# A change to a kernel

A Trainium2 kernel in raw Bass. Each change is traced through the code before it is run; then its result is given, and at the end why.

## The inputs

The reference program's inputs, by name, type and shape:

~~~text
L0_attn_x: float32 [4, 1024, 512]
L0_attn_conv_w: float32 [512, 1, 4]
L0_attn_conv_b: float32 [512]
L0_attn_xproj_w: float32 [160, 512]
L0_attn_dtproj_w: float32 [512, 128]
L0_attn_dtproj_b: float32 [512]
L0_attn_A_log: float32 [512, 16]
L0_attn_D_skip: float32 [512]
L0_ffn_Wg1: float32 [8, 512]
L0_ffn_Wg2: float32 [8, 8]
L0_ffn_Wup: float32 [8, 256, 512]
L0_ffn_bup: float32 [8, 256]
L0_ffn_Wdown: float32 [8, 512, 256]
L0_ffn_bdown: float32 [8, 512]
L0_c: float32 [4, 512]
L0_wmod: float32 [512, 3072]
~~~

## The kernel

This version passes the check below. Parts that the changes do not touch are left out, as marked.

~~~python
import concourse.bass as bass
from concourse import mybir
from contextlib import ExitStack
# ... lines 4 to 9 stand in the diff
    EPS = 1e-5
    ctx = ExitStack()
    with ctx:
        def sb(name, shape, dt=f32):
# ... lines 14 to 25 stand in the diff
        H2H = sb("H2H", [128, 4, FT], f32r)
        H2L = sb("H2L", [128, 4, FT], f32r)
        WUH = sb("WUH", [128, 4, 2048], f32r)
        WUL = sb("WUL", [128, 4, 2048], f32r)
        WD = sb("WD", [128, NM, D])
# ... lines 31 to 38 stand in the diff
        BUPH = sb("BUPH", [128, NM])
        AN = sb("AN", [128, 4, NS])
        CTX = sb("CTX", [128, 4, 4])
        SC = sb("SC", [128, 4, 4])
        MOD = sb("MOD", [128, 5, 4, 4])
        MT1 = sb("MT1", [128, 16])
        MT2 = sb("MT2", [128, 16])
        DGA = sb("DGA", [128, 4, 4])
        WG1 = sb("WG1", [128, 4, NE])
        WG2 = sb("WG2", [NE, NE])
        BDN = sb("BDN", [NE, D])
        ID = sb("ID", [128, 128])
        ONE = sb("ONE", [128, 1])
        MH = sb("MH", [128, 4])
        IO = sb("IO", [128, NE])
# ... lines 54 to 63 stand in the diff
        IX = sb("IX", [128, 2, NE], u32)
        IXF = sb("IXF", [128, 2, NE])
        DM = sb("DM", [128, 2])
        PE1 = sb("PE1", [128, 2])
        P1 = sb("P1", [128, 2])
        P2 = sb("P2", [128, 2])
        S1 = sb("S1", [128, 2, NE])
        S2 = sb("S2", [128, 2, NE])
        STT = sb("STT", [NE, FT])
        banks = [ctx.enter_context(nc.psum_tensor(f"pb{i}", [128, 512], f32)) for i in range(8)]
        DA, HT, RB = banks[0:3], banks[3:5], banks[5:8]
        bscr = nc.dram_tensor("bscr", [NC, NS, CT], f32).ap()
        sscr = nc.dram_tensor("sscr", [2 * NC, NE, FT], f32).ap()
        gscr = nc.dram_tensor("gscr", [4, D], f32).ap()
        sems = {e: ctx.enter_context(nc.semaphore(f"s_{e}")) for e in ("pe", "act", "dve", "pool")}
        queue = {e: [] for e in ("pe", "act", "dve", "pool", "sp")}
        count = {}
        tick = {}
        def after(e, names):
            for name in names:
                s, v = tick[name]
                queue[e].append(lambda eng, s=s, v=v: eng.wait_ge(s, v))
        def op(e, name, fn, *names):
            after(e, names)
            count[e] = count.get(e, 0) + 1
            tick[name] = (sems[e], count[e])
            queue[e].append(lambda eng: fn(eng).then_inc(sems[e], 1))
        def dma(sem, name, dst, src, *names):
            after("sp", names)
            if sem not in sems:
                sems[sem] = ctx.enter_context(nc.semaphore(f"s_{sem}"))
# ... lines 95 to 110 stand in the diff
            for k, (l, r) in enumerate(pairs):
                if k < n - 1:
                    queue["pe"].append(lambda eng, l=l, r=r, k=k: eng.matmul(bank, l, r, start=k == 0, stop=False))
                else:
                    op("pe", name, lambda eng: eng.matmul(bank, l, r, start=n == 1, stop=True))
        def tp(dst, src, name, *names):
            k = src.shape[0]
            op("pe", name, lambda eng: eng.transpose(dst, src, ID[0:k, 0:k]), *names)
        op("pool", "id0", lambda e: e.memset(ID[:], 0.0))
        op("pool", "id", lambda e: e.affine_select(out=ID[:], in_=ID[:], compare_op=ALU.not_equal, fill=1.0, base=0,
                                                   pattern=[[-1, 128]], channel_multiplier=1), "id0")
        op("pool", "one", lambda e: e.memset(ONE[:], 1.0))
        op("pool", "mh", lambda e: e.memset(MH[:], -0.5))
        op("pool", "io", lambda e: e.iota(IO[:], pattern=[[1, NE]], base=0, channel_multiplier=0,
                                          allow_small_or_imprecise_dtypes=True))
        x_v = x.rearrange("(c j p) d -> c p j d", p=128, j=4)
        dma("c", "ctx", CTX[:], ct)
# ... lines 128 to 135 stand in the diff
                dma("c3", "alog", AN[:], alog)
                dma("c4", "xp", XP[:], xpT.rearrange("(k p) e -> p k e", p=128))
                dma("c5", "dtp", DTP[:], dtT)
        dma("c6", "wg1", WG1[:], wg1T.rearrange("(k p) e -> p k e", p=128))
        dma("c7", "wg2", WG2[:], wg2T)
        dma("c8", "bup", BUP[:], bup)
        dma("c9", "bdn", BDN[:], bdn)
        op("act", "sc0", lambda e: e.activation(SC[:], CTX[:], ACT.Tanh, scale=0.5), "ctx")
        op("dve", "sc1", lambda e: e.scalar_tensor_tensor(out=SC[:], in0=SC[:], scalar=1.0, in1=CTX[:], op0=ALU.add,
                                                          op1=ALU.mult), "sc0", "ctx")
        op("dve", "sc", lambda e: e.tensor_scalar(SC[:], SC[:], 0.5, None, ALU.mult), "sc1")
        op("act", "an0", lambda e: e.activation(AN[:], AN[:], ACT.Exp), "alog")
        op("dve", "an", lambda e: e.tensor_scalar(AN[:], AN[:], -1.0, None, ALU.mult), "an0")
        op("dve", "buph", lambda e: e.tensor_scalar(BUPH[:], BUP[:], 0.5, None, ALU.mult), "bup")
        def clamp(src, dst, tmp, name, *names):
            op("dve", name + "a", lambda e: e.tensor_scalar(tmp, src, 0.0, 2.0, ALU.is_ge, ALU.mult), *names)
            op("dve", name + "b", lambda e: e.tensor_scalar(tmp, tmp, -1.0, None, ALU.add), name + "a")
            op("dve", name + "c", lambda e: e.tensor_tensor(dst, src, tmp, ALU.mult), name + "b")
            op("dve", name, lambda e: e.scalar_tensor_tensor(out=dst, in0=dst, scalar=0.25, in1=tmp, op0=ALU.max,
                                                             op1=ALU.mult), name + "c")
        for g in range(5):
            i, bank, free = take()
            for dt in range(4):
                mm(bank[:, dt * 4:dt * 4 + 4], ("modp", g, dt),
                   [(where[g][:, k, dt * 128:dt * 128 + 128], SC[:, k, :]) for k in range(4)],
                   ("wm", g), "sc", *free)
                free = ()
            dst = MOD[:, g].rearrange("p d b -> p (d b)")
            if g in (1, 4):
                op("dve", ("mod", g), lambda e, d=dst, b=bank: e.tensor_scalar(d, b[:, 0:16], 1.0, None, ALU.add),
                   ("modp", g, 3))
            elif g == 2:
                op("dve", ("mod0", g), lambda e, b=bank: e.tensor_copy(MT1[:], b[:, 0:16]), ("modp", g, 3))
                clamp(MT1[:], dst, MT2[:], "ga", ("mod0", g))
                tick[("mod", g)] = tick["ga"]
            else:
                op("dve", ("mod", g), lambda e, d=dst, b=bank: e.tensor_copy(d, b[:, 0:16]), ("modp", g, 3))
            give(i, ("mod", g) if g != 2 else ("mod0", g))
        op("dve", "dga", lambda e: e.tensor_tensor(DGA[:], MOD[:, 2], PV[:, :, 6:7].to_broadcast([128, 4, 4]),
# ... lines 175 to 181 stand in the diff
        dma("gs", "gs", gscr, GR0, "gb")
        def gbload(b):
            w = () if b < 2 else (("to", 4 * (b - 1) - 1, 1),)
            dma(f"gb{b % 2}", ("gb", b), GB[:, b % 2], gscr[b:b + 1, :].to_broadcast([128, D]), "gs", *w)
        gbload(0)
        gbload(1)
        def SA(g, dt, c):
            return MOD[:, g, dt, c // 2:c // 2 + 1]
        def PVc(dt, k):
            return PV[:, dt, k:k + 1]
        dma("wd", "wd", WD[:], wdT.rearrange("(m p) o -> p m o", p=128),
            ("modp", 0, 3), ("modp", 1, 3), ("modp", 2, 3), ("modp", 3, 3))
        def weights():
            th = []
            GV = G[:, 0:4096].rearrange("p (s n) -> p s n", s=2)
            wu_v = wupT.rearrange("(k p) n -> k p n", p=128)
# ... lines 198 to 256 stand in the diff
                       ("A", c, "xn", j), *free)
                    free = ()
            def ev(dt):
# ... lines 260 to 271 stand in the diff
            def conv(dt, k):
# ... lines 273 to 306 stand in the diff
                    CTM[:, a], bank[:, 0:128].rearrange("p (j n) -> p j n", j=4)[:, :, 16:32], ACT.Copy), ("A", c, "ct", 3),
                   *(() if c < 2 else (("acc", c - 2, NS - 1, 3),)))
# ... lines 309 to 341 stand in the diff
                    op("act", ("A", c, "ln", dt), lambda e, dt=dt: e.activation(XN[:, dt], XN[:, dt], ACT.Ln,
                                                                                bias=ONE[:, 0:1]),
                       ("A", c, "ex", dt), "one")
            th.append((4, ln))
            def fin(dt):
# ... lines 347 to 360 stand in the diff
                th.append((1, lambda dt=dt: fin2(dt)))
            return th
        htn = [0]
        htlast = [None, None]
        br_next = [0]
        def want_br(N):
            while br_next[0] <= min(N, NC * NS - 1):
                M = br_next[0]
                c, n = divmod(M, NS)
                if ("bw", c) not in tick or (M >= 2 and ("dbu", *divmod(M - 2, NS), 3) not in tick):
                    return
                w = () if M < 2 else (("dbu", *divmod(M - 2, NS), 3),)
# ... lines 373 to 385 stand in the diff
        def add_term(c, n, j, k):
            acc = ACC[:, c % 2, j]
            s = 1.0 if n < 0 else CTM[:, c % 2, j, n:n + 1]
# ... lines 389 to 441 stand in the diff
        def part_f(c, s):
            th = []
            F = ("F", c, s)
            cs = 2 * c + s
            j0 = 2 * s
# ... lines 447 to 459 stand in the diff
            def tr(dt):
                i, bank, free = take()
                box[dt] = (i, bank)
                for j in range(2):
                    tp(bank[:, j * 128:j * 128 + 128], XN2[:, j, dt * 128:dt * 128 + 128], (*F, "tr", dt, j),
                       (*F, "xn", j), *free)
                    free = ()
            def ev(dt):
                i, bank = box[dt]
                op("act", (*F, "h", dt), lambda e: e.activation(H2F[:, dt], bank[:, 0:FT], ACT.Identity,
                                                                scale=SA(4, dt, c), bias=SA(3, dt, c)),
                   (*F, "tr", dt, 1), ("mod", 4), ("mod", 3), *gfree[0])
                give(i, (*F, "h", dt))
            th.append((.3, lambda: tr(0)))
            for dt in range(4):
                if dt < 3:
                    th.append((.3, lambda dt=dt: tr(dt + 1)))
                th.append((.2, lambda dt=dt: ev(dt)))
            def split():
                pv = () if cs == 0 else (("up", cs - 1, NM - 1),)
                op("dve", (*F, "hh"), lambda e: e.tensor_copy(H2H[:], H2F), (*F, "h", 3), *pv)
                op("pool", (*F, "hl"), lambda e: e.tensor_tensor(H2L[:], H2F, H2H[:].bitcast(f32), ALU.subtract),
                   (*F, "hh"), *pv)
            def r1():
                i, bank, free = take()
                mm(bank[0:NE, 0:FT], (*F, "g1"), [(WG1[:, k], H2F[:, k]) for k in range(4)], "wg1", (*F, "h", 3),
                   *free)
                op("act", (*F, "tg"), lambda e: e.activation(TG, bank[0:NE, 0:FT], ACT.Tanh), (*F, "g1"),
                   *((("fin", cs - 1, 1),) if cs else ()))
                give(i, (*F, "tg"))
            def r2():
                i, bank, free = take()
                for j in range(2):
                    mm(bank[:, j * 8:j * 8 + 8], (*F, "g2", j), [(TG[:, j * 128:j * 128 + 128], WG2[:])], "wg2",
                       (*F, "tg"), *free)
                    free = ()
                op("dve", (*F, "lg"), lambda e: e.tensor_copy(LG[:].rearrange("p j e -> p (j e)"), bank[:, 0:16]),
                   (*F, "g2", 1))
                give(i, (*F, "lg"))
            def r3():
# ... lines 500 to 507 left out
                op("act", (*F, "e1"), lambda e: e.activation(PE1[:], DM[:], ACT.Exp), (*F, "dm"))
            def r4():
                op("dve", (*F, "p0"), lambda e: e.tensor_scalar(P1[:], PE1[:], 1.0, None, ALU.add), (*F, "e1"))
                op("dve", (*F, "p1"), lambda e: e.reciprocal(P1[:], P1[:]), (*F, "p0"))
                op("dve", (*F, "p2"), lambda e: e.tensor_tensor(P2[:], PE1[:], P1[:], ALU.mult), (*F, "p1"))
                for j in range(2):
                    op("dve", (*F, "s1", j), lambda e, j=j: e.tensor_scalar(
                        S1[:, j], IO[:], IXF[:, j, 0:1], P1[:, j:j + 1], ALU.is_equal, ALU.mult), (*F, "p1"),
                       (*F, "ixf"), "io")
                    op("dve", (*F, "s2", j), lambda e, j=j: e.tensor_scalar(
                        S2[:, j], IO[:], IXF[:, j, 1:2], P2[:, j:j + 1], ALU.is_equal, ALU.mult), (*F, "p2"))
                op("dve", (*F, "s"), lambda e: e.tensor_tensor(S1[:], S1[:], S2[:], ALU.add), (*F, "s2", 1),
                   (*F, "s1", 1))
            def r5():
                i, bank, free = take()
                for j in range(2):
                    tp(bank[0:NE, j * 128:j * 128 + 128], S1[:, j], (*F, "st", j), (*F, "s"), *free)
                    free = ()
                pv = () if cs == 0 else (("sw", cs - 1), ("down", cs - 1, 1))
                op("act", (*F, "stt"), lambda e: e.activation(STT[:], bank[0:NE, 0:FT], ACT.Copy), (*F, "st", 1),
                   *pv)
                give(i, (*F, "stt"))
                dma("sw", ("sw", cs), sscr[cs], STT[:], (*F, "stt"))
                for e in range(2):
                    srload(e)
            def srload(e):
                w = (("ys", cs, 2 * (e - 2) + 1),) if e >= 2 else (() if cs == 0 else (("ys", cs - 1, 2 * e + 13),))
                dma(f"sr{e % 2}", ("sr", cs, e), SR[:, e % 2], sscr[cs, e:e + 1, :].to_broadcast([128, FT]),
                    ("sw", cs), *w)
            th.append((.3, split))
            th.append((1.6, r1))
            th.append((.3, r2))
            th.append((.3, r3))
            th.append((.3, r4))
            th.append((.3, r5))
            def up(m):
                i, bank, free = take()
                box["u", m] = (i, bank)
                sl = slice(m * 128, m * 128 + 128)
                pairs = []
                for k in range(4):
                    pairs += [(WUH[:, k, sl], H2H[:, k]), (WUH[:, k, sl], H2L[:, k]), (WUL[:, k, sl], H2H[:, k])]
                mm(bank[:, 0:FT], ("up", cs, m), pairs, (*F, "hh"), (*F, "hl"), ("wlo", 3), *free)
            def act1(m):
# ... lines 552 to 558 stand in the diff
                    out=YS[:, m % 2], in0=bank[:, 0:FT], scalar=BUP[:, m:m + 1], in1=SR[:, (m // 2) % 2],
                    op0=ALU.add, op1=ALU.mult), ("th", cs, m), ("sr", cs, m // 2), *w)
                give(i, ("th", cs, m), ("ys", cs, m))
                if m % 2 and m // 2 + 2 < NE:
                    srload(m // 2 + 2)
            def act2(m):
                op("act", ("t1", cs, m), lambda e: e.activation(TH[:, m % 2], TH[:, m % 2], ACT.Copy, scale=0.5,
                                                                bias=0.5), ("th", cs, m))
                op("pool", ("g", cs, m), lambda e: e.tensor_tensor(GG[:, m], TH[:, m % 2], YS[:, m % 2], ALU.mult),
                   ("t1", cs, m), ("ys", cs, m), (*F, "g1"), (*F, "hl"), (*F, "tr", 3, 1))
            for m in range(NM + 2):
                def step(m=m):
                    if m == 0 and c % 2 == 0 and s == 0 and 0 < c // 2 < 3:
                        gbload(c // 2 + 1)
                    if m < NM:
                        up(m)
                    if 1 <= m <= NM:
                        act1(m - 1)
                    if m >= 2:
                        act2(m - 2)
                th.append((1.3, step))
            def down(j, h):
                if h == 0:
                    i, bank, free = take()
                    box["d", j] = (i, bank)
                    after("pe", ("bdn", (*F, "stt"), *free))
                    queue["pe"].append(lambda eng: eng.matmul(bank[:], STT[:, j * 128:j * 128 + 128], BDN[:],
                                                              start=True, stop=False))
                i, bank = box["d", j]
                after("pe", (("g", cs, 4 * h + 3), "wd"))
                for m in range(4 * h, 4 * h + 4):
                    l, r = GG[:, m, j * 128:j * 128 + 128], WD[:, m]
                    if m < NM - 1:
                        queue["pe"].append(lambda eng, l=l, r=r: eng.matmul(bank[:], l, r, start=False, stop=False))
                    else:
                        op("pe", ("down", cs, j), lambda eng, l=l, r=r: eng.matmul(bank[:], l, r, start=False,
                                                                                   stop=True))
            def post(j):
                i, bank = box["d", j]
                w = (("g", cs, NM - 1),) if j == 0 else (("fin", cs, 0),)
                op("dve", ("to", cs, j), lambda e: e.tensor_tensor(TO, bank[:], GB[:, (c // 2) % 2], ALU.mult),
                   ("down", cs, j), ("gb", c // 2), *w)
                give(i, ("to", cs, j))
                acc = ACC[:, c % 2, j0 + j]
                op("pool", ("fin", cs, j), lambda e: e.tensor_tensor(acc, acc, TO, ALU.add), ("to", cs, j))
                r0 = c * CT + (j0 + j) * 128
                dma(f"o{j0 + j}", ("out", c, j0 + j), out[r0:r0 + 128, :], acc, ("fin", cs, j))
            for j in range(2):
                for h in range(4):
                    th.append((3.4, lambda j=j, h=h: down(j, h)))
                    if j == 1 and h == 1:
                        th.append((.1, lambda: post(0)))
            def last():
                post(1)
                gfree[0] = (("down", cs, 1),)
            th.append((.1, last))
# ... lines 615 to 631 stand in the diff
            for c in (NC - 1,):
                after("sp", (("out", c, j),))
        after("sp", (("bw", NC - 1), ("sw", 2 * NC - 1)))
        block = ctx.enter_context(nc.Block())
        @block.sync
        def _(eng):
            for f in queue["sp"]:
                f(eng)
        @block.gpsimd
        def _(eng):
            for f in queue["pool"]:
                f(eng)
        @block.scalar
        def _(eng):
            for f in queue["act"]:
                f(eng)
        @block.vector
        def _(eng):
            for f in queue["dve"]:
                f(eng)
        @block.tensor
        def _(eng):
            for f in queue["pe"]:
                f(eng)
def kernel(L0_attn_x, L0_attn_conv_w, L0_attn_conv_b, L0_attn_xproj_w, L0_attn_dtproj_w, L0_attn_dtproj_b,
           L0_attn_A_log, L0_attn_D_skip, L0_ffn_Wg1, L0_ffn_Wg2, L0_ffn_Wup, L0_ffn_bup, L0_ffn_Wdown,
           L0_ffn_bdown, L0_c, L0_wmod):
    import numpy as np
    import concourse.bacc as bacc
    from concourse.bass_utils import run_bass_kernel_spmd
    def col(a):
        return np.asarray(a).reshape(4, 128, -1).transpose(1, 0, 2)
    pvec = np.concatenate([col(np.asarray(L0_attn_conv_w).reshape(512, 4)), col(L0_attn_conv_b),
                           col(L0_attn_dtproj_b), col(L0_attn_D_skip)], axis=2)
    ins = {
        "x": np.asarray(L0_attn_x).reshape(T, D),
        "pvec": pvec,
        "alog": col(L0_attn_A_log),
        "ct": col(np.asarray(L0_c).T),
# ... lines 671 to 686 left out
    args.append(nc.dram_tensor("out_0", (T, D), mybir.dt.float32, kind="ExternalOutput").ap())
# ... lines 688 to 690 left out
~~~

## The check

Each version is built for the chip and then run in the instruction-level simulator with its race detector on. The run must end, and the outputs must be finite and agree with the reference within bounds. A version can fail by a data race, a semaphore race, a deadlock, NaN or inf, wrong values, a read of memory that it has not written, or a refusal by the build. The simulator fills memory that was never written with NaN and refuses most reads of bytes that still belong to an earlier tile. The race detector takes semaphore waits and drains, with what follows from them, as order. Queue order serves between TensorE's matmuls and transposes, except in the row-tile case below; on another engine it does not order a compute instruction's write after an earlier compute instruction's read, whatever the distance. It also counts as data races, when nothing orders them, two engines on one PSUM bank and 32-partition quadrant, reads included; two matmuls from different row tiles of one tiling mode into one bank and quadrant; and two Pool instructions in which different Q7 cores both read or both write the same 16 partitions, the cores being counted from each operand's start partition. A wait on an engine's compute instruction covers its earlier compute instructions. Most reads of SBUF or PSUM bytes last written under another tensor's name are refused, padding included.

## Change 1, to the kernel above

~~~diff
--- before.py
+++ after.py
@@ -4,6 +4,7 @@
 T, D, NS, NC = 4096, 512, 16, 8
 CT, FT = 512, 256
 NE, NM = 8, 16
+AHEAD, F_END, A_END = 2, 0.97, 0.9
 def adaln_kernel(nc, x, pvec, alog, ct, wmod, xpT, dtT, wg1T, wg2T, wupT, bup, wdT, bdn, out):
     f32, f32r, u32 = mybir.dt.float32, mybir.dt.float32r, mybir.dt.uint32
     ALU, ACT = mybir.AluOpType, mybir.ActivationFunctionType
@@ -14,12 +15,13 @@
             return ctx.enter_context(nc.sbuf_tensor(name, shape, dt))
         ACC = sb("ACC", [128, 2, 4, D])
         U = sb("U", [128, 4, CT])
-        DEL = sb("DEL", [128, 2, 4, CT])
+        DELP = sb("DELP", [128, 2, 4, CT + 3])
+        DEL = DELP[:, :, :, 3:CT + 3]
         DU = sb("DU", [128, 2, 4, CT])
         BR = sb("BR", [128, 2, CT])
         DB = sb("DB", [128, 3, CT])
         H = sb("H", [128, 2, 4, CT])
-        G = sb("G", [128, 4112])
+        G = sb("G", [128, 4096])
         TH = sb("TH", [128, 2, FT])
         YS = sb("YS", [128, 2, FT])
         SR = sb("SR", [128, 2, FT])
@@ -31,8 +33,6 @@
         GB = sb("GB", [128, 2, D])
         XP = sb("XP", [128, 4, 160])
         DTP = sb("DTP", [128, D])
-        DTT = TH[:].rearrange("p s t -> p (s t)")
-        BCT = DTT
         TO = YS[:].rearrange("p s t -> p (s t)")
         PV = sb("PV", [128, 4, 7])
         BUP = sb("BUP", [128, NM])
@@ -54,10 +54,8 @@
         CTM = sb("CTM", [128, 2, 4, NS])
         ST = sb("ST", [128, NS, 4])
         HC = sb("HC", [128, 4, 3])
-        BS = sb("BS", [128, 4, 6])
-        MV = sb("MV", [128, 4, 2])
-        RS = sb("RS", [128, 4])
-        NMR = sb("NMR", [128, 4])
+        NA = [sb(f"NA{i}", [128, 4, k]) for i, k in enumerate((6, 2, 1, 1))]
+        NF = [sb(f"NF{i}", [128, 2, k]) for i, k in enumerate((6, 2, 1, 1))]
         TG = YS[0:NE, 0, :]
         LG = sb("LG", [128, 2, NE])
         MX = sb("MX", [128, 2, NE])
@@ -95,16 +93,18 @@
             count[sem] = count.get(sem, 0) + 16
             tick[name] = (sems[sem], count[sem])
             queue["sp"].append(lambda eng: eng.dma_start(dst, src).then_inc(sems[sem], 16))
-        ring = {"at": 0, "held": [None] * 3}
-        def take():
-            i = ring["at"] % 3
-            ring["at"] += 1
-            last = ring["held"][i]
-            ring["held"][i] = "open"
+        held = [None] * 3
+        turn = [0]
+        def take(i=None):
+            if i is None:
+                i = 1 + turn[0] % 2
+                turn[0] += 1
+            last = held[i]
+            held[i] = "open"
             assert last != "open"
             return i, RB[i], () if last is None else last
         def give(i, *names):
-            ring["held"][i] = names
+            held[i] = names
         def mm(bank, name, pairs, *names):
             after("pe", names)
             n = len(pairs)
@@ -128,8 +128,9 @@
         dma("c2", "pv", PV[:], pvec)
         wm_v = wmod.rearrange("(k p) (g n) -> g p k n", p=128, g=6)
         WDv = WD[:].rearrange("p (g k) d -> p g k d", g=4)
-        where = [WDv[:, 0], WDv[:, 1], WDv[:, 2], WDv[:, 3], DEL[:, 1], DU[:, 1]]
-        dma("x", ("x", 0), ACC[:, 0], x_v[0])
+        where = [WDv[:, 0], WDv[:, 1], WDv[:, 2], WDv[:, 3], DEL[:, 1], G[:, 0:2048].rearrange("p (k n) -> p k n", k=4)]
+        dma("x", ("x", 0), DU[:, 0], x_v[0])
+        dma("xa", ("xa", 0), ACC[:, 0], x_v[0])
         for g in range(6):
             dma(f"wm{g}", ("wm", g), where[g], wm_v[g])
             if g == 2:
@@ -175,7 +176,7 @@
                                                    ALU.mult), "ga", "pv")
         i, bank, free = take()
         mm(bank[0:4, :], "gbp", [(SC[:, k, :], where[5][:, k, :]) for k in range(4)], ("wm", 5), "sc", *free)
-        GR0, GR1 = G[0:4, 0:D], G[0:4, D:2 * D]
+        GR0, GR1 = G[0:4, 2048:2048 + D], G[0:4, 2048 + D:2048 + 2 * D]
         op("dve", "gb0", lambda e: e.tensor_copy(GR0, bank[0:4, :]), "gbp")
         give(i, "gb0")
         clamp(GR0, GR0, GR1, "gb", "gb0")
@@ -198,59 +199,60 @@
             def quarter(k):
                 s = k % 2
                 w = () if k < 2 else (("wlo", k - 2),)
-                dma(f"wu{s}", ("wu", k), GV[:, s], wu_v[k], *w, ("del", 0, 3), ("A", 0, "u", 3, 0))
+                dma(f"wu{s}", ("wu", k), GV[:, s], wu_v[k], *w, "gs")
                 op("act", ("whi", k), lambda e: e.activation(WUH[:, k], GV[:, s], ACT.Copy), ("wu", k))
                 op("pool", ("wlo", k), lambda e: e.tensor_tensor(WUL[:, k], GV[:, s], WUH[:, k].bitcast(f32),
                                                                  ALU.subtract), ("whi", k), ("wu", k))
             for k in range(4):
                 th.append((4, lambda k=k: quarter(k)))
             return th
-        HM = G[:, 2048:4108].rearrange("p (d t) -> p d t", d=4)
-        XN = G[:, 0:2048].rearrange("p (j d) -> p j d", j=4)
-        def norm_stats(key, tiles, free):
+        def norm_stats(key, tiles, free, BS, MV, RS, NMR):
             n = len(tiles)
             for j, (ap, w) in enumerate(tiles):
                 op("dve", (key, "bs", j), lambda e, j=j, ap=ap: e.bn_stats(BS[:, j], ap), w, *free)
             for j in range(n):
                 op("dve", (key, "mv", j), lambda e, j=j: e.bn_aggr(MV[:, j], BS[:, j]), (key, "bs", j))
             def second():
-                op("pool", (key, "r0"), lambda e: e.tensor_scalar(RS[:, 0:n], MV[:, 0:n, 1], EPS, None, ALU.add),
+                op("pool", (key, "r0"), lambda e: e.tensor_scalar(RS[:, 0:n, 0], MV[:, 0:n, 1], EPS, None, ALU.add),
                    (key, "mv", n - 1))
-                op("pool", (key, "rs"), lambda e: e.tensor_tensor(RS[:, 0:n], RS[:, 0:n], MH[:, 0:n], ALU.pow),
+                op("pool", (key, "rs"), lambda e: e.tensor_tensor(RS[:, 0:n, 0], RS[:, 0:n, 0], MH[:, 0:n], ALU.pow),
                    (key, "r0"))
-                op("pool", (key, "n0"), lambda e: e.tensor_tensor(NMR[:, 0:n], MV[:, 0:n, 0], RS[:, 0:n], ALU.mult),
+                op("pool", (key, "n0"), lambda e: e.tensor_tensor(NMR[:, 0:n, 0], MV[:, 0:n, 0], RS[:, 0:n, 0], ALU.mult),
                    (key, "rs"))
-                op("pool", (key, "nm"), lambda e: e.tensor_scalar(NMR[:, 0:n], NMR[:, 0:n], -1.0, 1.0, ALU.mult,
+                op("pool", (key, "nm"), lambda e: e.tensor_scalar(NMR[:, 0:n, 0], NMR[:, 0:n, 0], -1.0, 1.0, ALU.mult,
                                                                   ALU.mult), (key, "n0"))
             return second
-        prev_norm = [()]
-        gfree = [("gs",)]
+        gfree = [()]
         def part_a(c):
             th = []
             a = c % 2
-            acc = ACC[:, a]
+            HM, XN = DELP[:, a], DU[:, a]
+            DTT, BCT = XN[:, 3], XN[0:32, 2]
+            old = () if c < 2 else (("da", c - 2, NS - 1, 3), ("dbu", c - 2, NS - 1, 3))
+            if c == 1:
+                old = (("modp", 4, 3),)
             if c > 0:
-                th.append((.1, lambda: dma("x", ("x", c), acc, x_v[c], *[("out", c - 2, j) for j in range(4) if c >= 2])))
+                th.append((.1, lambda: dma("x", ("x", c), XN, x_v[c], *old)))
             box = {}
             def stats():
-                box["2"] = norm_stats(("A", c), [(acc[:, j], ("x", c)) for j in range(4)], prev_norm[0])
-                prev_norm[0] = (("A", c, "xn", 3),)
+                box["2"] = norm_stats(("A", c), [(XN[:, j], ("x", c)) for j in range(4)],
+                                      (("A", c - 1, "xn", 3),) if c else (), *NA)
             th.append((1, stats))
             th.append((.1, lambda: box["2"]()))
             def xn(j):
-                op("act", ("A", c, "xn", j), lambda e: e.activation(XN[:, j], acc[:, j], ACT.Identity,
-                                                                    scale=RS[:, j:j + 1], bias=NMR[:, j:j + 1]),
-                   (("A", c), "nm"), *gfree[0])
+                op("act", ("A", c, "xn", j), lambda e: e.activation(XN[:, j], XN[:, j], ACT.Identity,
+                                                                    scale=NA[2][:, j], bias=NA[3][:, j]),
+                   (("A", c), "nm"))
             for j in range(4):
                 th.append((.3, lambda j=j: xn(j)))
             def pad():
                 if c % 2:
-                    op("pool", ("pad", c), lambda e: e.tensor_copy(HM[:, :, 0:3], HC[:]), ("hc", c - 1), *gfree[0])
+                    op("pool", ("pad", c), lambda e: e.tensor_copy(HM[:, :, 0:3], HC[:]), ("hc", c - 1), *old)
                 else:
-                    op("pool", ("pad", c), lambda e: e.memset(HM[:, :, 0:3], 0.0), *gfree[0])
+                    op("pool", ("pad", c), lambda e: e.memset(HM[:, :, 0:3], 0.0), *old)
             th.append((.1, pad))
             def tr(dt):
-                i, bank, free = take()
+                i, bank, free = take(0)
                 box[dt] = (i, bank)
                 for j in range(4):
                     tp(bank[:, j * 128:j * 128 + 128], XN[:, j, dt * 128:dt * 128 + 128], ("A", c, "tr", dt, j),
@@ -260,12 +262,12 @@
                 i, bank = box[dt]
                 op("act", ("A", c, "hm", dt), lambda e: e.activation(HM[:, dt, 3:515], bank[:], ACT.Identity,
                                                                      scale=SA(1, dt, c), bias=SA(0, dt, c)),
-                   ("A", c, "tr", dt, 3), ("mod", 1), ("mod", 0), *gfree[0])
+                   ("A", c, "tr", dt, 3), ("mod", 1), ("mod", 0), *old)
                 give(i, ("A", c, "hm", dt))
                 if dt == 3 and c % 2 == 0:
                     op("pool", ("hc", c), lambda e: e.tensor_copy(HC[:], HM[:, :, 512:515]), ("A", c, "hm", 3),
                        *((("pad", c - 1),) if c > 1 else ()))
-                w = (("utr", c - 1),) if c > 0 else ()
+                w = (("flip", c - 1, -1, 3, 3),) if c > 0 else ()
                 op("act", ("A", c, "u", dt, 3), lambda e: e.activation(U[:, dt], HM[:, dt, 3:515], ACT.Identity,
                                                                        scale=PVc(dt, 3), bias=PVc(dt, 4)),
                    ("A", c, "hm", dt), "pv", *w)
@@ -273,34 +275,32 @@
                 op("dve", ("A", c, "u", dt, k), lambda e: e.scalar_tensor_tensor(
                     out=U[:, dt], in0=HM[:, dt, k:k + 512], scalar=PVc(dt, k), in1=U[:, dt], op0=ALU.mult,
                     op1=ALU.add), ("A", c, "u", dt, k + 1), ("pad", c))
-            th.append((.4, lambda: tr(0)))
             for dt in range(4):
-                if dt < 3:
-                    th.append((.4, lambda dt=dt: tr(dt + 1)))
-                th.append((.4, lambda dt=dt: ev(dt)))
+                th.append((1, lambda dt=dt: tr(dt)))
+                th.append((1, lambda dt=dt: ev(dt)))
             for dp in (0, 2):
                 for k in (2, 1, 0):
                     for dt in (dp, dp + 1):
-                        th.append((.6, lambda dt=dt, k=k: conv(dt, k)))
+                        th.append((1, lambda dt=dt, k=k: conv(dt, k)))
             us = [("A", c, "u", dt, 0) for dt in range(4)]
             def proj():
-                i, bank, free = take()
+                i, bank, free = take(0)
                 mm(bank[0:32, :], ("A", c, "bcp"), [(XP[:, k, 128:160], U[:, k]) for k in range(4)], "xp", *us, *free)
                 box["bc"] = (i, bank)
-                i, bank, free = take()
+            def proj1():
+                i, bank, free = take(0)
                 mm(bank[:], ("A", c, "dtp"), [(XP[:, k, 0:128], U[:, k]) for k in range(4)], *free)
                 box["dt"] = (i, bank)
             def proj2():
                 i, bank = box["bc"]
-                w = ((("A", c - 1, "dz", 3),) if c > 0 else ()) + ((("g", 2 * c - 3, NM - 1),) if c > 1 else ())
-                op("act", ("A", c, "bct"), lambda e: e.activation(BCT[0:32, :], bank[0:32, :], ACT.Copy),
-                   ("A", c, "bcp"), *w)
+                op("act", ("A", c, "bct"), lambda e: e.activation(BCT, bank[0:32, :], ACT.Copy),
+                   ("A", c, "bcp"), ("A", c, "tr", 3, 3))
                 give(i, ("A", c, "bct"))
                 dma("bw", ("bw", c), bscr[c], BCT[0:16, :], ("A", c, "bct"))
             def proj3():
-                i, bank, free = take()
+                i, bank, free = take(0)
                 for j in range(4):
-                    tp(bank[:, j * 32:j * 32 + 32], BCT[0:32, j * 128:j * 128 + 128], ("A", c, "ct", j),
+                    tp(bank[:, j * 32:j * 32 + 32], BCT[:, j * 128:j * 128 + 128], ("A", c, "ct", j),
                        ("A", c, "bct"), *free)
                     free = ()
                 op("act", ("ctm", c), lambda e: e.activation(
@@ -309,33 +309,30 @@
                 give(i, ("ctm", c))
             def proj4():
                 i, bank = box["dt"]
-                op("act", ("A", c, "dtt"), lambda e: e.activation(DTT, bank[:], ACT.Copy), ("A", c, "dtp"),
-                   ("bw", c), ("A", c, "ct", 3))
+                op("act", ("A", c, "dtt"), lambda e: e.activation(DTT, bank[:], ACT.Copy), ("A", c, "dtp"))
                 give(i, ("A", c, "dtt"))
-            th.append((4, proj))
+            th.append((2, proj))
             th.append((1, proj2))
             th.append((1, proj3))
-            th.append((3, proj4))
+            th.append((2, proj1))
+            th.append((1, proj4))
             def dz(dt):
-                i, bank, free = take()
+                i, bank, free = take(0)
                 box["z", dt] = (i, bank)
                 mm(bank[:], ("A", c, "dz", dt), [(DTP[:, dt * 128:dt * 128 + 128], DTT)], "dtp",
                    ("A", c, "dtt"), *free)
             def sp(dt):
                 i, bank = box["z", dt]
                 op("act", ("A", c, "ab", dt), lambda e: e.activation(XN[:, dt], bank[:], ACT.Abs, bias=PVc(dt, 5)),
-                   ("A", c, "dz", dt))
-                w = () if c < 2 else (("dbu", c - 2, NS - 1, 3),)
+                   ("A", c, "dz", dt), *((("bw", c), ("A", c, "ct", 3)) if dt == 2 else ()))
                 op("dve", ("A", c, "m", dt), lambda e: e.tensor_scalar(DEL[:, a, dt], bank[:], PVc(dt, 5), 0.0,
                                                                        ALU.add, ALU.max), ("A", c, "ab", dt),
-                   *(() if c < 2 else (("da", c - 2, NS - 1, 3),)), *((("modp", 4, 3),) if c == 1 else ()))
+                   ("A", c, "u", dt, 0), *((("hc", c),) if c % 2 == 0 else ()))
                 give(i, ("A", c, "ab", dt), ("A", c, "m", dt))
                 op("act", ("A", c, "ex", dt), lambda e: e.activation(XN[:, dt], XN[:, dt], ACT.Exp, scale=-1.0),
                    ("A", c, "ab", dt))
-            th.append((1, lambda: dz(0)))
             for dt in range(4):
-                if dt < 3:
-                    th.append((1, lambda dt=dt: dz(dt + 1)))
+                th.append((1, lambda dt=dt: dz(dt)))
                 th.append((1, lambda dt=dt: sp(dt)))
             def ln():
                 for dt in range(4):
@@ -347,14 +344,12 @@
                 op("pool", ("del", c, dt), lambda e: e.tensor_tensor(DEL[:, a, dt], DEL[:, a, dt], XN[:, dt],
                                                                      ALU.add), ("A", c, "ln", dt), ("A", c, "m", dt))
             def fin2(dt):
-                w = () if c < 2 else (("dbu", c - 2, NS - 1, 3),)
                 op("dve", ("du", c, dt), lambda e: e.scalar_tensor_tensor(
                     out=DU[:, a, dt], in0=DEL[:, a, dt], scalar=SA(2, dt, c), in1=U[:, dt], op0=ALU.mult,
-                    op1=ALU.mult), ("del", c, dt), *w)
+                    op1=ALU.mult), ("del", c, dt))
                 op("act", ("ud", c, dt), lambda e: e.activation(U[:, dt], U[:, dt], ACT.Copy,
                                                                 scale=DGA[:, dt, c // 2:c // 2 + 1]),
                    ("du", c, dt), "dga", ("A", c, "dtp"))
-                gfree[0] = (("del", c, 3), ("A", c, "u", 3, 0))
             for dt in range(4):
                 th.append((1, lambda dt=dt: fin(dt)))
             for dt in range(4):
@@ -373,13 +368,13 @@
                 dma(f"br{M % 2}", ("br", c, n), BR[:, M % 2], bscr[c, n:n + 1, :].to_broadcast([128, CT]),
                     ("bw", c), *w)
                 br_next[0] += 1
-        def flip(c, n, j, src, ready):
+        def flip(c, n, j, src, *ready):
             k = htn[0] % 2
             htn[0] += 1
             w = () if htlast[k] is None else (htlast[k],)
             for dt in range(4):
                 tp(HT[k][:, dt * 128:dt * 128 + 128], src[:, dt, j * 128:j * 128 + 128], ("flip", c, n, j, dt),
-                   ready, *w)
+                   *ready, *w)
                 w = ()
             htlast[k] = ("acc", c, n, j)
             return k
@@ -389,53 +384,70 @@
             op("dve", ("acc", c, n, j), lambda e: e.scalar_tensor_tensor(out=acc, in0=HT[k][:], scalar=s, in1=acc,
                                                                          op0=ALU.mult, op1=ALU.add),
                ("flip", c, n, j, 3), ("ctm", c) if n < 0 else ("acc", c, n - 1, j))
-        def scan_chunk(c, th):
-            total = sum(w for w, _ in th)
-            done, at = 0.0, 0
-            a = c % 2
+        def load_acc(c):
+            dma("xa", ("xa", c), ACC[:, c % 2], x_v[c], *[("out", c - 2, j) for j in range(4) if c >= 2])
+        def feed(c, k):
+            if k >= 4 * NS:
+                c, k = c + 1, k - 4 * NS
+            if c == NC or ("da", c, k // 4, k % 4) in tick or ("del", c, k % 4) not in tick:
+                return
+            n, dt = divmod(k, 4)
+            a, kk = c % 2, (c * NS + n) * 4 + dt
+            want_br(c * NS + n)
+            w = () if kk < 3 else (("scan", *divmod((kk - 3) // 4, NS), (kk - 3) % 4),)
+            op("act", ("da", c, n, dt), lambda e: e.activation(DA[kk % 3][:], DEL[:, a, dt], ACT.Exp,
+                                                               scale=AN[:, dt, n:n + 1]), ("del", c, dt), "an", *w)
+            op("pool", ("dbu", c, n, dt), lambda e: e.tensor_tensor(DB[:, kk % 3], DU[:, a, dt],
+                                                                    BR[:, (c * NS + n) % 2], ALU.mult),
+               ("du", c, dt), ("br", c, n), *w)
+        def scan(c, n, dt):
+            kk = (c * NS + n) * 4 + dt
+            ini = 0.0 if c % 2 == 0 else ST[:, n, dt:dt + 1]
+            w = () if c * NS + n < 2 else (("flip", *divmod(c * NS + n - 2, NS), 3, 3),)
+            op("dve", ("scan", c, n, dt), lambda e: e.tensor_tensor_scan(
+                H[:, n % 2, dt], DA[kk % 3][:], DB[:, kk % 3], ini, ALU.mult, ALU.add), ("da", c, n, dt),
+               ("dbu", c, n, dt), *w, *((("st", c - 1, n),) if c % 2 else ()))
+        def scan_chunk(c, streams, until):
+            sums = [sum(w for w, _ in th) for th in streams]
+            done, at = [0.0] * len(streams), [0] * len(streams)
+            def background(part):
+                for i, th in enumerate(streams):
+                    while at[i] < len(th) and done[i] < sums[i] * min(1.0, part / until[i]):
+                        th[at[i]][1]()
+                        done[i] += th[at[i]][0]
+                        at[i] += 1
             ks = {}
-            for j in range(4):
-                ks[j] = flip(c, -1, j, U, ("ud", c, 3))
-                add_term(c, -1, j, ks[j])
+            for k in range(AHEAD):
+                feed(c, k)
+            ks[0] = flip(c, -1, 0, U, ("ud", c, 3), ("xa", c))
+            for n in range(NS):
+                for q in range(4):
+                    feed(c, 4 * n + q + AHEAD)
+                    if q == 0:
+                        want_br(c * NS + n + 1)
+                    scan(c, n, q)
+                    add_term(c, n - 1, q, ks[q])
+                    if q < 3:
+                        ks[q + 1] = flip(c, n - 1, q + 1, U if n == 0 else H[:, (n - 1) % 2], ("scan", c, n - 1, 3)
+                                         if n else ("ud", c, 3))
+                    else:
+                        ks[0] = flip(c, n, 0, H[:, n % 2], ("scan", c, n, 3))
+                    if q == 1 and n > 0 and c % 2 == 0:
+                        state(c, n - 1)
+                    background((4 * n + q + 1) / 64)
+            background(9)
+            for k in range(AHEAD):
+                feed(c, 4 * NS + k)
+            for q in range(4):
+                add_term(c, NS - 1, q, ks[q])
+                if q < 3:
+                    ks[q + 1] = flip(c, NS - 1, q + 1, H[:, (NS - 1) % 2], ("scan", c, NS - 1, 3))
+            if c % 2 == 0:
+                state(c, NS - 1)
             tick[("utr", c)] = tick[("flip", c, -1, 3, 3)]
-            for n in range(NS + 1):
-                if n < NS:
-                    want_br(c * NS + n + 1)
-                for q in range(4):
-                    if n < NS:
-                        dt = q
-                        kk = (c * NS + n) * 4 + dt
-                        p, s = kk % 3, kk % 3
-                        o = lambda back, nm: () if kk < back else ((nm, *divmod((kk - back) // 4, NS), (kk - back) % 4),)
-                        op("act", ("da", c, n, dt), lambda e, dt=dt, n=n, p=p: e.activation(
-                            DA[p][:], DEL[:, a, dt], ACT.Exp, scale=AN[:, dt, n:n + 1]), ("del", c, dt), "an",
-                           *o(3, "scan"))
-                        op("pool", ("dbu", c, n, dt), lambda e, dt=dt, n=n, s=s: e.tensor_tensor(
-                            DB[:, s], DU[:, a, dt], BR[:, (c * NS + n) % 2], ALU.mult), ("du", c, dt), ("br", c, n),
-                           *o(3, "scan"))
-                        ini = 0.0 if c % 2 == 0 else ST[:, n, dt:dt + 1]
-                        w = () if c * NS + n < 2 else (("flip", *divmod(c * NS + n - 2, NS), 3, 3),)
-                        op("dve", ("scan", c, n, dt), lambda e, dt=dt, n=n, p=p, s=s, ini=ini: e.tensor_tensor_scan(
-                            H[:, n % 2, dt], DA[p][:], DB[:, s], ini, ALU.mult, ALU.add), ("da", c, n, dt),
-                           ("dbu", c, n, dt), *w, *((("st", c - 1, n),) if c % 2 else ()))
-                    if n > 0:
-                        add_term(c, n - 1, q, ks[q])
-                        if q < 2:
-                            ks[q + 2] = flip(c, n - 1, q + 2, H[:, (n - 1) % 2], ("scan", c, n - 1, 3))
-                    if q == 3 and n < NS:
-                        for j in (0, 1):
-                            ks[j] = flip(c, n, j, H[:, n % 2], ("scan", c, n, 3))
-                        if c % 2 == 0:
-                            op("act", ("st", c, n), lambda e, n=n: e.activation(ST[:, n], H[:, n % 2, :, CT - 1],
-                                                                                ACT.Copy), ("scan", c, n, 3))
-                    goal = total * min(1.0, (n * 4 + q + 1) / 62)
-                    while at < len(th) and done < goal:
-                        th[at][1]()
-                        done += th[at][0]
-                        at += 1
-            while at < len(th):
-                th[at][1]()
-                at += 1
+        def state(c, n):
+            op("act", ("st", c, n), lambda e: e.activation(ST[:, n], H[:, n % 2, :, CT - 1], ACT.Copy),
+               ("scan", c, n, 3))
         XN2 = G[:, 0:1024].rearrange("p (j d) -> p j d", j=2)
         H2F = G[:, 1024:2048].rearrange("p (d t) -> p d t", d=4)
         GG = G[:, 0:4096].rearrange("p (m t) -> p m t", m=NM)
@@ -447,13 +459,12 @@
             box = {}
             def stats():
                 box["2"] = norm_stats(F, [(ACC[:, c % 2, j0 + j], ("acc", c, NS - 1, j0 + j)) for j in range(2)],
-                                      prev_norm[0])
-                prev_norm[0] = ((*F, "xn", 1),)
+                                      () if cs == 0 else (("F", *divmod(cs - 1, 2), "xn", 1),), *NF)
             th.append((.7, stats))
             th.append((.3, lambda: box["2"]()))
             def xn(j):
                 op("act", (*F, "xn", j), lambda e: e.activation(XN2[:, j], ACC[:, c % 2, j0 + j], ACT.Identity,
-                                                                scale=RS[:, j:j + 1], bias=NMR[:, j:j + 1]),
+                                                                scale=NF[2][:, j], bias=NF[3][:, j]),
                    (F, "nm"), *gfree[0])
             for j in range(2):
                 th.append((.4, lambda j=j: xn(j)))
@@ -552,7 +563,7 @@
                 i, bank = box["u", m]
                 w = () if cs * NM + m < 2 else (("g", *divmod(cs * NM + m - 2, NM)),)
                 if m < 2:
-                    w += (("A", min(c + 1, NC - 1), "dz", 3),) + ((("fin", cs - 1, 1),) if cs else ())
+                    w += (("fin", cs - 1, 1),) if cs else ()
                 op("act", ("th", cs, m), lambda e: e.activation(TH[:, m % 2], bank[:, 0:FT], ACT.Tanh, scale=0.5,
                                                                 bias=BUPH[:, m:m + 1]), ("up", cs, m), "buph", *w)
                 op("dve", ("ys", cs, m), lambda e: e.scalar_tensor_tensor(
@@ -615,17 +626,17 @@
             return th
         for _, t in part_a(0):
             t()
-        gfree[0] = (("del", 0, 3), ("A", 0, "u", 3, 0))
         for c in range(NC):
-            th = []
             if c == 0:
-                th += weights()
-                th.append((.1, lambda: gfree.__setitem__(0, (("wlo", 2), ("wlo", 3)))))
+                f = weights() + [(.1, lambda: gfree.__setitem__(0, (("wlo", 2), ("wlo", 3))))]
             else:
-                th += part_f(c - 1, 0) + part_f(c - 1, 1)
-            if c + 1 < NC:
-                th += part_a(c + 1)
-            scan_chunk(c, th)
+                f = part_f(c - 1, 0) + part_f(c - 1, 1)
+            if 0 < c < NC - 1:
+                f.append((.1, lambda c=c: load_acc(c + 1)))
+            elif c == 0:
+                load_acc(1)
+            a = part_a(c + 1) if c + 1 < NC else []
+            scan_chunk(c, [f, a], [F_END, A_END])
         for _, t in part_f(NC - 1, 0) + part_f(NC - 1, 1):
             t()
         for j in range(4):
~~~

### Trace

1. Hunks in order.
- Constants AHEAD=2, F_END=0.97, A_END=0.9.
- DEL becomes cols 3:515 of `DELP` [128,2,4,515]; G shrinks to 4096.
- DTT and BCT leave TH.
- BS/MV/RS/NMR become sets NA and NF.
- The bank ring becomes `take(i)`: bank 0 on request, otherwise banks 1 and 2 alternating.
- wm5 moves to G[:,0:2048]; x(0) goes to DU[:,0]; a new DMA xa(0) goes to ACC[:,0] on semaphore "xa".
- GR0/GR1 move to G cols 2048 and up.
- Quarters wait on "gs".
- part_a works in DELP[:,a] and DU[:,a].
- scan_chunk is rewritten with feed/scan/state, `load_acc` and two streams.
- act1 drops the dz wait.

2. Space. Large tensors: ACC 16384, U 8192, DELP 16480, DU 16384, BR 4096, DB 6144, H 16384, G 16384, TH+YS+SR 6144, H2H+H2L 8192, WUH+WUL 65536, WD 32768, GB 4096, XP 2560, DTP 2048, total 221792. The small ones add about 6400, giving about 228200 of 229376. Net growth is 96 (DELP) − 64 (G) + 80 (NF) = 112 bytes, at most 192 when each is rounded to 32. The rounding of the other small tensors adds roughly 300, so about 228500. It fits in 224 KiB, in the same region that the passing version already occupied.

3. Norm sets. `RS[:, 0:n, 0]` is [128,n] against `MH[:, 0:n]`; `scale=NA[2][:, j]` is [128,1]. The bs of chunk c waits on xn 3 of c−1, which waited on nm, hence on mv. The pool's r0 waits on the new mv, so RS is not rewritten under an xn that still reads it. NF chains the same way through F xn 1. Ordered.

4. wm5 in G. gbp reads G[:,0:2048]; gb0 waits on gbp; the clamp ends in "gb"; the gs DMA waits on "gb"; a quarter writes GV after `"gs"`. That covers both halves, GR1 included.

5. HM over DEL. Does m overwrite HM before a reader is done? conv k=0 of a dt is last in its chain and m waits on `("A", c, "u", dt, 0)`; hc, the pool's reader for even c, is waited on too. Old readers at c≥2 are da (ACT) and dbu (Pool), both in `old`. For c=1, `old` is modp 4,3, the reader of wm4 in DEL[:,1]. Columns 0:3 come from pad, and conv waits on it. All bytes are written before they are read.

6. XN in DU. The in-place xn waits on nm, behind every bs. BCT lies in XN[0:32,2] and bct waits on tr 3,3. ab 2 overwrites it behind bw(c) and ct 3. DTT is XN[:,3]; dz reads it, and ab 3 waits on dz 3. du writes each DU tile after del, which read the same tile. Clean.

7. Banks. Bank 0 users follow tr/ev, proj/proj2, proj3, proj1/proj4, dz/sp, each closed before the next take, so `assert last != "open"` holds. In part_f: tr0 on one bank, tr1 on the other, ev0, tr2; up likewise holds two; down 0 and down 1 hold both until post(0). Two banks suffice. ab and m both read bank 0, but m waits on ab, and the next dz waits on both.

8. feed indices. Before scan k, feed(k+2) waits on scan k−1, which is already recorded. At k=62, feed(64) goes to chunk c+1 and needs du and br. The a stream finishes once (k+1)/64 ≥ 0.9, that is k=57, so du and bw exist. br M=16(c+1) needs dbu (c,14,3), present by then. No missing name. DA[kk%3] and DB reuse wait on scan kk−3.

9. H and state. scan n+1 rewrites the buffer that st(n−1) reads on ACT. st(n−1) is queued at q=1 of step n, and da(n+1,0) at q=2 behind it; scan n+1 waits on that da, which covers the earlier ACT instruction. For n=15, state comes after the tail feeds, but scan (c+1,1) waits on a later da. PE reads are covered by `("flip", ..., 3, 3)`.

10. U. u(dt,3) of chunk c waits on flip (c−1,−1,3,3). That flip is emitted at k=2, while ev(0) comes out at k=3 (about 3.5 of the a stream's units done). The name is recorded and the order holds.

11. Semaphore "x". x(0) and x(1) share it. Between them the SP queue holds `dma("bw", ("bw", c), ... ("A", c, "bct"))` for c=0, and bct depends on x(0). SP therefore cannot issue x(1) until x(0) has landed. The same holds for each later c.

12. Semaphore "xa". xa(0) is issued near the start, value 16. Before scan_chunk(0), `elif c == 0: load_acc(1)` queues xa(1), value 32, with the wait list `[("out", c - 2, j) for j in range(4) if c >= 2]`, empty at c=1. Does something on SP make xa(0) complete first? The bw(0) wait reaches bct, proj, conv, xn and x(0), which uses semaphore "x" and DU. The other SP waits are gb, modp, gs and the like. None depends on ACC. The only consumer of xa(0) is `flip(c, -1, 0, U, ("ud", c, 3), ("xa", c))` on PE, `wait_ge(xa, 16)`, queued in scan_chunk(0) and not awaited by SP before xa(1).

13. So both transfers may be in flight against one wait for 16. The Trainium skill's DMA page says that completion is not FIFO per issuing engine, and that two DMAs in flight sharing a semaphore can fill each other's count. xa(1)'s 16, or 8 from each, can meet the wait meant for xa(0). Then add_term(0,−1,0) would read and write ACC[:,0] while x is still arriving. Distance in time does not order it. This is a wait that different increments can meet.

14. Later xa: load_acc(2) waits on out(0,j), which descends from acc of chunk 0 and therefore from the xa(0) wait. It is also queued in chunk 1; out(0) descends through DVE acc terms, and post(0) comes after chunk 1's first flip in emission, but no SP wait names xa(1) directly. This is secondary to step 12. The o semaphores stay separated: load_acc(c+1) waits on out(c−1) before out(c) is queued, and the final pair is awaited by its total only.

15. Weighing. Buffer reuse and banks close by named waits. The one open place is "xa" in chunk 0, present on every build because load_acc(1) carries no wait. The forecast is a semaphore race on the wait for xa ≥ 16, with the ACC access behind it left unordered as its consequence.

Verdict before the run: it fails with a semaphore race (chance of passing: 9 in 100).

### Result

The version passed the check.

## Why change 1 passed

A near version failed with a data race:

~~~text
RaceCondition: Single-core race (core 0)
WRITE(DELP) without proper synchronization with prior op READ(DELP) which is Pool instruction #16, but this WRITE is only synchronized with Pool instructions through #15.
Prior Instruction I-1049 :  PL TensorCopy wait:S[s_act]>=13 out=[dt.float32@HC_set:[[12, 128], [1, 12]]] in=[dt.float32@DELP_set+512:[[4120, 128], [515, 4], [1, 3]]]  update:S[s_pool]++1
[cut]
~~~

From that version to this one:

~~~diff
--- before.py
+++ after.py
@@ -328,5 +328,5 @@
                 op("dve", ("A", c, "m", dt), lambda e: e.tensor_scalar(DEL[:, a, dt], bank[:], PVc(dt, 5), 0.0,
                                                                        ALU.add, ALU.max), ("A", c, "ab", dt),
-                   ("A", c, "u", dt, 0))
+                   ("A", c, "u", dt, 0), *((("hc", c),) if c % 2 == 0 else ()))
                 give(i, ("A", c, "ab", dt), ("A", c, "m", dt))
                 op("act", ("A", c, "ex", dt), lambda e: e.activation(XN[:, dt], XN[:, dt], ACT.Exp, scale=-1.0),
~~~

The change lays HM over DEL in one `DELP` slot: `DEL = DELP[:, :, :, 3:CT + 3]`. On even chunks Pool's `HC[:]` copy reads `HM[:, :, 512:515]`, columns that `m` later overwrites on the vector engine. `("A", c, "u", dt, 0)` orders the convolution reads, but nothing on that chain waits for the copy. The added `*((("hc", c),) if c % 2 == 0 else ())` does.

The near version lacks only that term. Its message names the read, a Pool TensorCopy from `DELP_set+512` into `HC_set`, and a write synchronized with Pool only through #15 where #16 was needed. It does not name the writer; `m` is likely, since the differing line is its wait.

The accumulator loads also hold. `xa` (0) precedes `wm5` on SP. The `gs` DMA waits on `"gb"`, which follows `gbp` and so `("wm", 5)`, and `load_acc(1)` is queued later. By the Trainium skill's DMA page an increment lands after every earlier write from that SDMA engine, and 128 partitions use all 16. So `xa` (0) has landed before `xa` (1) issues. Whether the detector reasons this way is not printed.

On a chip. No chip run of this version is shown, and a pass in the simulator leaves that open.

The trace in hindsight. Step 12 went wrong: "The other SP waits are gb, modp, gs and the like. None depends on ACC." It asked only for a consumer of ACC. `gbp` waits on `("wm", 5)`, a 16-engine load queued after `xa` (0), and SP waits for `"gb"` before `gs`. The skill's strongly ordered increment, across queues of one engine, then covers `xa` (0). Step 13 used only the warning about transfers in flight together, without checking that they can be.

Step 14 left later pairs loose. `flip(c, -1, 0, U, ("ud", c, 3), ("xa", c))` is queued on PE before `down` for chunk c-1, so `("out", c - 1, j)`, awaited by `load_acc(c + 1)`, already implies `xa` (c).

Step 10 is off by one: with weights totalling 49.5, `ev(0)` comes at k=4, since 3.5 exceeds the k=3 goal of about 3.44. The order still holds. Step 8 is off by one too: `fin2(3)` starts with 48.5 done, under the k=56 goal of about 48.98, so the a stream ends at k=56, and its conclusion holds. Step 5 was right about `hc`, but `dbu` reads `DU`, not `DEL`; another reader of `DEL` is `du`, and `old` covers it because `dbu` waits on `du`.

To carry over. When DMAs share a semaphore, check whether the issuing queue waits, between them, on anything fed by a later 16-engine DMA of that same queue. When one buffer is laid over another, list every engine's readers of the shared columns, side copies included.
